# A change to a kernel

A Trainium2 kernel in raw Bass. Each change is traced through the code before it is run; then its result is given, and at the end why.

## The inputs

The reference program's inputs, by name, type and shape:

~~~text
x: float32 [8, 100, 512]
ctx_1024: float32 [8, 722, 512]
L0_attn_Wi: float32 [512, 512]
L0_attn_bi: float32 [512]
L0_attn_Wg: float32 [512, 512]
L0_attn_bg: float32 [512]
L0_attn_Wo: float32 [512, 512]
L0_attn_bo: float32 [512]
L0_xattn_gamma_media: float32 [512]
L0_xattn_beta_media: float32 [512]
L0_xattn_gamma_lat: float32 [512]
L0_xattn_beta_lat: float32 [512]
L0_xattn_Wq: float32 [512, 1024]
L0_xattn_bq: float32 [1024]
L0_xattn_Wkv: float32 [512, 2048]
L0_xattn_bkv: float32 [2048]
L0_xattn_Wo: float32 [1024, 512]
L0_xattn_bo: float32 [512]
L0_ffn_Wr: float32 [512, 8]
L0_ffn_br: float32 [8]
L0_ffn_W1: float32 [8, 512, 2048]
L0_ffn_W2: float32 [8, 2048, 512]
~~~

## The kernel

This version passes the check below. Parts that the changes do not touch are left out, as marked.

~~~python
from contextlib import ExitStack
import numpy as np
import concourse.bass as bass
from concourse import mybir
from concourse.alu_op_type import AluOpType as ALU
F32 = mybir.dt.float32
F32R = mybir.dt.float32r
I32 = mybir.dt.int32
ACT = mybir.ActivationFunctionType
AX = mybir.AxisListType.X
B, T, D = 8, 100, 512
MEDIA = 722
HEADS, DH = 8, 128
INNER = HEADS * DH
FFN, E = 2048, 8
P = 128
ND = D // P
NTOK = B * T
EPS = 1e-5
HALF = 4
HT = HALF * T
MC = -(-MEDIA // P)
KC = MC + 1
# ... lines 24 to 27 left out
KLAST = KEYS - (KC - 1) * P
DUP = P // 2
assert 0 < LAT0 < T and KLAST <= DUP
SH = [412, KEYS - 412]
ROWS = HEADS * T
RT = -(-ROWS // P)
RLAST = ROWS - (RT - 1) * P
# ... lines 35 to 37 left out
NOV = NTOK // TILE
NSLOT = E + NOV + 2
# ... lines 40 to 44 left out
NREC = 2 + E
# ... lines 46 to 59 left out
class Chain:
    def __init__(self, eng, sem):
        self.eng, self.sem, self.n, self.turn, self.per = eng, sem, 0, None, 0
    def add(self, ins):
        ins.then_inc(self.sem, 1)
        self.n += 1
        return ins
    def join(self):
        v = self.n if self.turn is None else self.turn * self.per + self.n
        self.eng.wait_ge(self.sem, v)
# ... lines 70 to 79 left out
        self.banks, self.read, self.begin, self.n, self.turn, self.per = banks, read, begin, 0, 0, 0
# ... lines 81 to 94 left out
class Memory:
# ... lines 96 to 109 left out
    def over(self, other, name, shape, dtype=F32, skip=0):
        at = self.where(other) + skip * 4
        return self.nc.alloc_sbuf_tensor_at(name, shape, dtype, offset=at)
def build(nc, a, out):
    mem = Memory(nc)
    ctx = ExitStack()
    def sem(name):
        return ctx.enter_context(nc.semaphore(name))
    bank = [ctx.enter_context(nc.psum_tensor(f"bank{k}", [P, 512], F32)) for k in range(8)]
# ... lines 119 to 125 left out
    d_tok = dram("scr_tokens", (NTOK + 1, D))
# ... lines 127 to 133 left out
    wr = mem("wr", [P, ND, E])
    raw_at = mem.at
    raw = mem("raw", [P, KC, D])
# ... lines 137 to 142 stand in the diff
    eid = mem("eid", [P, B, E])
    ones8 = mem("ones8", [P, E])
    inner = mem("inner", [P, E, B])
    sizes = mem("sizes", [P, NOV])
    tokv = mem("tokv", [P, B])
    iota = mem("iota", [P, P])
    before = mem("before", [P, P])
    ones = mem("ones", [P, P])
# ... lines 151 to 153 left out
    wv_l = mem.over(wv, "wv_l", [P, ND, INNER], F32R)
    qf = mem("qf", [P, HEADS, ND, T])
    base_b = base + 6 * ND * D * 4
    mem.at = base_b
# ... lines 158 to 171 left out
    zf = mem("zf", [P, HEADS, ND, T])
# ... lines 173 to 175 left out
    mvx = mem("mvx", [P, 2])
# ... lines 177 to 181 left out
    wo_h = mem.over(qf, "wo_h", [P, HEADS, D], F32R)
    wo = mem.over(xt_h, "wo", [P, HEADS, D])
    wo_l = mem.over(xt_h, "wo_l", [P, HEADS, D], F32R)
    zn = HALF * ND * T
    z_at = [(raw, 0), (raw, zn), (xt_h, HEADS * D), (qt_h, 0), (xn_h, 2 * HEADS * HT)]
    zr = [mem.over(t, f"zr{k}", [P, HALF, ND, T], skip=n) for k, (t, n) in enumerate(z_at)]
    z_l = [mem.over(t, f"z_l{k}", [P, HALF, ND, T], F32R, skip=n) for k, (t, n) in enumerate(z_at)]
    z_h = [mem.over(qt_h, f"z_h{k}", [P, HALF, ND, T], F32R, skip=(k + 1) * zn) for k in range(3)]
# ... lines 190 to 197 stand in the diff
    w3.append(mem("w3_2", [P, ND, D]))
    w3_h.append(mem("w3_h2", [P, ND, D], F32R))
    w3_l = [mem.over(w3[k], f"w3_l{k}", [P, ND, D], F32R) for k in range(3)]
    wk = mem.over(w3[0], "wk", [P, HEADS, D])
    wk_l = mem.over(w3[0], "wk_l", [P, HEADS, D], F32R)
    wk_h = mem.over(w3_h[0], "wk_h", [P, HEADS, D], F32R)
# ... lines 204 to 206 left out
    hs = mem("hs", [P, ND, NTOK])
    hs_h = mem("hs_h", [P, ND, NTOK], F32R)
    hs_l = mem.over(hs, "hs_l", [P, ND, NTOK], F32R)
    boa = mem.over(hs_h, "boa", [P, D])
    st = [mem.over(hs_h, f"st{k}", [P, HALF, ND, T], skip=k * HALF * ND * T) for k in range(2)]
    st += [mem.over(w3[2], f"st{k}", [P, HALF, ND, T], skip=(k - 2) * HALF * ND * T) for k in (2, 3)]
    st.append(mem.over(xh, "st4", [P, HALF, ND, T], skip=B * D - HALF * ND * T))
# ... lines 214 to 244 left out
    mem.at = base
    home = [mem.at + k * 4 * FC * 4 for k in range(16)]
    wsh, wsl = [], []
    for k, (high, low) in enumerate([(0, 1), (2, 3), (8, 13), (14, 15), (4, 5), (6, 7), (9, 10), (11, 12)]):
        mem.at = home[high]
        wsh.append(mem(f"wsh{k}", [P, 4, FC], F32R))
        mem.at = home[low]
        wsl.append(mem(f"wsl{k}", [P, 4, FC], F32R))
    assert home[-1] + 4 * FC * 4 <= mem.where(pt_h[0])
    stage = [mem.over(pt_h[0], f"stage{k}", [P, 4, FC], skip=k * 4 * FC) for k in range(4)]
    mem.at = mem.where(zf)
# ... lines 256 to 260 left out
    ohp = mem.over(x1b[0], "ohp", [P, B, P])
    mem.at = raw_at
    gat = mem("gat", [P, D])
    x3g = mem("x3g", [P, D])
    x2g = mem("x2g", [P, D])
    yo = mem("yo", [P, D])
# ... lines 267 to 276 stand in the diff
    eq = mem("eq", [P, B, E])
    kmx = mem("kmx", [P, B])
# ... lines 279 to 281 left out
    pin = mem("pin", [P, B])
# ... lines 283 to 286 left out
    ovc = mem("ovc", [P, E])
    upto = mem("upto", [P, E, B])
# ... lines 289 to 299 stand in the diff
    s_ca, s_wq, s_cc, s_zout = sem("s_ca"), sem("s_wq"), sem("s_cc"), sem("s_zout")
    s_dve, s_act, s_pool = sem("s_dve"), sem("s_act"), sem("s_pool")
    s_mva, s_rsa, s_xha, s_tpa, s_tea = sem("s_mva"), sem("s_rsa"), sem("s_xha"), sem("s_tpa"), sem("s_tea")
    s_wa, s_wah, s_wal, s_tha, s_hsh, s_hsl = (sem(n) for n in ("s_wa", "s_wah", "s_wal", "s_tha", "s_hsh", "s_hsl"))
    s_lnout, s_bkm, s_padq, s_padp = sem("s_lnout"), sem("s_bkm"), sem("s_padq"), sem("s_padp")
    s_wkh, s_wkl, s_qah, s_qal, s_qd = sem("s_wkh"), sem("s_wkl"), sem("s_qah"), sem("s_qal"), sem("s_qd")
    s_ugp, s_ugs, s_hsc, s_xr = sem("s_ugp"), sem("s_ugs"), sem("s_hsc"), sem("s_xr")
    s_op, s_x1, s_lnr, s_x1r = sem("s_op"), sem("s_x1"), sem("s_lnr"), sem("s_x1r")
    s_tpl, s_tel, s_qp, s_qe, s_out_a = sem("s_tpl"), sem("s_tel"), sem("s_qp"), sem("s_qe"), sem("s_out_a")
    s_qout = [sem(f"s_qout{k}") for k in range(5)]
    s_apart = sem("s_apart")
    s_rawz, s_lat = sem("s_rawz"), sem("s_lat")
    s_cp, s_ce, s_cout = sem("s_cp"), sem("s_ce"), sem("s_cout")
    s_raw = [sem("s_raw0"), sem("s_raw1")]
    s_mvr, s_rsr, s_ln = (sem(n) for n in ("s_mvr", "s_rsr", "s_ln"))
    s_qb, s_cq, s_cqfree, s_zd = (sem(n) for n in ("s_qb", "s_cq", "s_cqfree", "s_zd"))
    s_wvd, s_wvh, s_wvl, s_wod, s_woh, s_wol = (sem(n) for n in (
        "s_wvd", "s_wvh", "s_wvl", "s_wod", "s_woh", "s_wol"))
    s_zl = [sem(f"s_zl{k}") for k in range(5)]
    s_zh, s_zlo, s_vp, s_oth, s_otl, s_yd, s_x2 = (sem(n) for n in (
        "s_zh", "s_zlo", "s_vp", "s_oth", "s_otl", "s_yd", "s_x2"))
    s_x1l, s_x2out = [sem("s_x1l0"), sem("s_x1l1")], [sem("s_x2out0"), sem("s_x2out1")]
    s_tb, s_zb = sem("s_tb"), sem("s_zb")
    s_tread, s_zread = [sem("s_tread0"), sem("s_tread1")], [sem("s_zread0"), sem("s_zread1")]
# ... lines 324 to 333 stand in the diff
        "s_gat", "s_gfree", "s_x3g", "s_xtp", "s_xth", "s_xtl"))
    s_hp, s_gelu, s_htp, s_hth, s_htl, s_yp, s_yo, s_out, s_yofree = (sem(n) for n in (
        "s_hp", "s_gelu", "s_htp", "s_hth", "s_htl", "s_yp", "s_yo", "s_out", "s_yofree"))
    def bc(vec, n, parts=P):
        return vec.rearrange("(o n) -> o n", o=1).broadcast_to([parts, n])
    plan = [("S", 3), ("N", 2), ("PT", 1), ("S", 4), ("N", 3), ("B+", 0), ("Z", (0, 0)), ("PT", 2), ("N", 4), ("B+",
            1), ("S", 5), ("L+", 0), ("Z", (0, 1)), ("PT", 3), ("Z", (0, 2)), ("L+", 1), ("Z", (0, 3)), ("S", 6),
# ... lines 341 to 346 left out
    for what, k in plan:
        if what in ("T+", "Q+", "S+", "N+", "PT+"):
# ... lines 349 to 356 left out
    splits = {("Z", (0, 1)): [("WV", 0)], ("Z", (0, 2)): [("WV", 1)], ("Z", (0, 3)): [("WV", 2)],
              ("Z", (1, 0)): [("WV", 3)],
              ("PT", 6): [("U", 0)], ("Z", (2, 0)): [("U", 1), ("WO", 0)], ("Z", (2, 1)): [("U", 2), ("WO", 1)],
              ("Z", (2, 2)): [("WO", 2), ("WO", 3)]}
# ... lines 361 to 375 stand in the diff
    def rings():
        return Ring(tbank, s_tread, 0), Ring(zbank, s_zread, 1)
# ... lines 378 to 386 left out
        for what, k in events:
# ... lines 388 to 412 left out
        last = half * (HEADS + HEADS * ND) + HEADS + h * ND + ND - 1
# ... lines 414 to 421 left out
    def slots(eng, body, chain=None, per=0):
        eng.wait_ge(s_ctl, 1)
# ... lines 424 to 454 left out
    with ctx:
        block = ctx.enter_context(nc.Block())
        @block.sync
        def _(sp):
# ... lines 459 to 521 left out
            for half in range(2):
# ... lines 523 to 539 left out
                if not half:
# ... lines 541 to 547 left out
                    sp.dma_start(d_tok[NTOK:NTOK + 1, :], pr[0][0:1, 0:D]).then_inc(s_zout, 16)
# ... lines 549 to 552 left out
            sp.sem_inc(s_zd, 16)
# ... lines 554 to 558 left out
            def write_z(b):
                for k in range(2):
                    sp.wait_ge(s_zread[k], b * (ZB_USES // 2) + ZB_USES // 2 + 1)
                sp.dma_start(d_z[b], zf[:].rearrange("p h c t -> p (h c t)")).then_inc(s_zd, 16)
# ... lines 563 to 580 left out
            def finish(b):
                sp.wait_ge(s_x2, b + 1)
                sp.dma_start(d_tok[b * T:(b + 1) * T, :], x2b[b % 2][0:T, :]).then_inc(s_x2out[b % 2], 16)
# ... lines 584 to 631 left out
            sp.wait_ge(s_gat, 16)
# ... lines 633 to 635 left out
        def _(pool):
            ch = Chain(pool, s_pool)
            pool.memset(raw[:], 0.0).then_inc(s_rawz, 1)
            def inv_std(dst, var, n, parts, made, at, done, scale=0.0, plus=EPS):
# ... lines 640 to 648 left out
                pool.sem_inc(done, 1)
            def apart():
                pool.sem_inc(s_apart, 1)
# ... lines 652 to 654 left out
            for g in range(2):
                bs = slice(HALF * g, HALF * g + HALF)
# ... lines 657 to 662 left out
            def residuals(bs):
                pool.wait_ge(s_lnr, bs[-1] + 1)
                for b in bs:
                    pool.tensor_tensor(xin[0:T, b, :], xin[0:T, b, :], box[0:T, :], ALU.add).then_inc(s_x1r, 1)
                pool.wait_ge(s_x1r, bs[-1] + 1)
            for n, (what, g) in enumerate(stds):
                bs = slice(2 * g, 2 * g + 2)
# ... lines 670 to 674 left out
            def router_std(b):
                pool.wait_ge(s_mvx, b + 1)
                apart()
                ch.add(pool.tensor_copy(rec[0:T, b + 1, 0:1], mvx[0:T, 0:1]))
                ch.add(pool.tensor_scalar(rsx[0:T, 0:1], mvx[0:T, 1:2], EPS, 0.0, ALU.add, ALU.add))
                ch.join()
                ch.add(pool.tensor_tensor(rec[0:T, b + 1, 1:2], rsx[0:T, 0:1], phalf[0:T, 0:1], ALU.pow))
                ch.join()
                pool.sem_inc(s_rsx, 1)
# ... lines 684 to 691 left out
            pool.wait_ge(s_idx, 1)
            for k in range(2):
                pool.wait_ge(s_x2out[k], 16 * B // 2)
            pool.sem_inc(s_yofree, 1)
# ... lines 696 to 707 stand in the diff
                pool.wait_ge(s_yo, n + 2)
                apart()
                pool.indirect_dma_start(
                    out=out, out_offset=bass.IndirectOffsetOnAxis(ap=idc[:, 1:2], axis=0),
                    in_=yo[:], in_offset=None, bounds_check=NTOK - 1, oob_is_err=False).then_inc(s_out, 16)
                gather(n + 2)
                pool.wait_ge(s_out, n * 16 + 16)
                pool.sem_inc(s_yofree, 1)
# ... lines 716 to 718 left out
            pool.wait_ge(s_gat, last_slot * 16 + 48)
        @block.tensor
        def _(pe):
            def keep_running(dest, rows, n):
                for _ in range(n):
                    pe.matmul(dest[:], rows[:, 0:P], rows, start=True, stop=True)
# ... lines 725 to 775 left out
            def project(half, u, run):
# ... lines 777 to 788 left out
                for h in range(HEADS):
                    pe.wait_ge(s_wkl, h // 4 + 1)
                    pe.wait_ge(s_qal, half * HEADS + h + 1)
                    for dc in range(ND):
                        free_unit(pe, u - 4)
                        part = (slice(None), h, slice(dc * P, (dc + 1) * P))
# ... lines 795 to 814 left out
            def apart():
                pe.sem_inc(s_apart, 1)
            def run(b, events):
                for what, k in events:
# ... lines 819 to 867 left out
                    elif what == "Z":
# ... lines 869 to 877 left out
                        d = slice(dc * P, (dc + 1) * P)
# ... lines 879 to 884 left out
                    elif what == "D":
                        tb.all_read(pe)
                        tb.take()
                        pe.sem_inc(s_tb, 1)
            def finish(events):
                for what, k in events:
                    b = k
                    if what == "V":
                        half, h = divmod(k, HEADS)
                        if k == 0:
# ... lines 895 to 900 stand in the diff
                            pe, bank[k % 4][:, 0:HT].rearrange("p (b t) -> p b t", b=HALF),
                            [((wv_h[:, c, h * P:(h + 1) * P], wv_l[:, c, h * P:(h + 1) * P]),
                              (z_h[k % 3][:, :, c, :], z_l[k % 5][:, :, c, :])) for c in range(ND)], True, True
                            ).then_inc(s_vp, 1)
                    elif what == "Y":
                        half = b // HALF
                        cols = slice((b % HALF) * T, (b % HALF + 1) * T)
# ... lines 908 to 910 left out
                        else:
                            pe.wait_ge(s_x2, b - 1)
                        for h in range(HEADS):
                            pe.wait_ge(s_otl, half * HEADS + h + 1)
                            last = split_products(pe, zbank[b % 2][0:T, :],
# ... lines 916 to 936 stand in the diff
                tb.at(b, TB_USES, TB0)
                zb.at(b, ZB_USES, 0)
# ... lines 939 to 941 left out
            keep_running(bank[0], w3_h[2][:, 0, :], 3)
            latents(range(2, HALF))
            keep_running(bank[0], w3_h[2][:, 0, :], 4)
            queries(run)
            for s in s_zread:
                pe.sem_inc(s, 1)
            run(0, rest)
            pe.wait_ge(s_ce, 2)
# ... lines 950 to 968 stand in the diff
                    last = pe.transpose(bank[4][:, c * P:(c + 1) * P], x3g[:, c * P:(c + 1) * P], ident[:])
                last.then_inc(s_xtp, 1)
            def slot(n, e, last):
                for what, k in slot_plan:
                    if what == "X":
                        tokens(n + 1)
                    elif what == "M":
# ... lines 976 to 981 left out
                        split_products(
                            pe, bank[k % 2][:],
                            [((xg_h[:, c, :], xg_l[:, c, :]), (wsh[q][:, c, :], wsl[q][:, c, :]))
                             for c in range(ND)], True, True).then_inc(s_hp, 1)
                    elif what == "H":
# ... lines 987 to 991 left out
                    elif what == "O":
# ... lines 993 to 997 left out
                        last = split_products(
                            pe, bank[6][:],
                            [((ht_h[k % 2][:, c, :], ht_l[k % 2][:, c, :]),
# ... lines 1001 to 1007 stand in the diff
            def high_weight(k):
                act.wait_ge((s_w3 + [s_wq, s_wq])[k], 16)
                act.copy(weights_a(k, w3_h, wq_h), weights_a(k, w3, wq)).then_inc(s_wah, 1)
            for b in range(B):
# ... lines 1012 to 1014 left out
                act.copy(xa_h[:, :, b * T:(b + 1) * T], bank[b][:, 0:ND * T].rearrange("p (c t) -> p c t", c=ND)
# ... lines 1016 to 1019 left out
            def gates(e):
                if e >= 2:
                    act.wait_ge(s_hsc, e - 1)
                for w, dst in enumerate((ug, gg)):
                    for half in range(2):
                        n = 4 * e + 2 * w + half
                        act.wait_ge(s_ugp, n + 1)
                        act.activation(dst[e % 2][:, half * HT:(half + 1) * HT], bank[n % 4][:, 0:HT],
                                       (ACT.Identity, ACT.Sigmoid)[w], bias=ab[:, w, e:e + 1]).then_inc(s_ugs, 1)
            def high_states(e):
# ... lines 1030 to 1032 left out
                act.copy(hs_h[:, e, :], hs[:, e, :]).then_inc(s_hsh, 1)
# ... lines 1034 to 1041 left out
            for k in range(2):
                act.wait_ge(s_wk, 16)
                act.copy(wk_h[:, 4 * k:4 * k + 4, :], wk[:, 4 * k:4 * k + 4, :]).then_inc(s_wkh, 1)
# ... lines 1045 to 1050 left out
            def run(b, events):
                for what, k in events:
# ... lines 1053 to 1058 left out
                    elif what == "X":
                        if k < KC - 1:
                            act.copy(xn_h[:, k, :], raw[:, k, :]).then_inc(s_xnh, 1)
                        else:
                            act.copy(xn_h[0:DUP, k, :], raw[0:DUP, k, :])
                            act.copy(xn_l[:, k, :], raw[:, k, :]).then_inc(s_xnh, 1)
# ... lines 1065 to 1076 left out
                    elif what in "SE":
# ... lines 1078 to 1085 left out
                        o, tail = 4 * (k % 2), SH[1] - KLAST
# ... lines 1087 to 1117 left out
                    elif what == "WV":
                        act.wait_ge(s_wvd, 16)
                        act.copy(wv_h[:, k, :], wv[:, k, :]).then_inc(s_wvh, 1)
                    elif what == "WO":
                        act.wait_ge(s_wod, 16)
                        act.wait_ge(s_qread, B * 3 * ND)
                        act.copy(wo_h[:, 2 * k:2 * k + 2, :], wo[:, 2 * k:2 * k + 2, :]).then_inc(s_woh, 1)
                    elif what == "U":
                        high_unit(k)
            def high_unit(j):
# ... lines 1128 to 1130 left out
                act.copy(z_h[j % 3][:], zr[j % 5][:]).then_inc(s_zh, 1)
            def high_weights(e, q):
                act.wait_ge(s_w[q % 4], e * 32 + 16 * (q // 4) + 16)
                act.copy(wsh[q][:], stage[q % 4][:]).then_inc(s_wh, 1)
            def finish(events):
                for what, k in events:
                    if what == "V":
# ... lines 1138 to 1141 left out
                        act.activation(ot_h[:, h, :], bank[k % 4][:, 0:HT], ACT.Identity, bias=bv[:, h:h + 1]
                                       ).then_inc(s_oth, 1)
                    elif what == "U":
# ... lines 1145 to 1152 stand in the diff
            def batch(b, events):
                tb.at(b, TB_USES, TB0)
                zb.at(b, ZB_USES, 0)
# ... lines 1156 to 1158 left out
            for u, (what, half, h, dc) in enumerate(q_units):
# ... lines 1160 to 1167 left out
                elif by_act[u]:
# ... lines 1169 to 1174 left out
                    act.activation(st[k][:, :, dc, :], bank[u % 4][:, 0:HT].rearrange("p (b t) -> p b t", b=HALF),
                                   ACT.Identity, scale=float(DH) ** -0.5).then_inc(s_qe, 1)
# ... lines 1177 to 1180 left out
                if (what, h, dc) == ("k", HEADS - 1, ND - 1):
                    act.wait_ge(s_cp, half + 1)
                    act.activation(c8[0:HEADS, half, :], zbank[half][0:HEADS, 0:HT], ACT.Identity,
                                   scale=float(DH) ** -0.5).then_inc(s_ce, 1)
# ... lines 1185 to 1192 left out
            def tokens(n):
                act.wait_ge(s_xtp, n + 1)
                act.copy(xg_h[:], bank[4][:].rearrange("p (c t) -> p c t", c=ND)).then_inc(s_xth, 1)
            def slot(n, e, last):
                for what, k in slot_plan:
# ... lines 1198 to 1204 left out
                    elif what == "M":
                        act.wait_ge(s_hp, n * NF + k + 1)
                        act.activation(hid[k % 2][:], bank[k % 2][:], ACT.Gelu).then_inc(s_gelu, 1)
                    elif what == "H":
                        act.wait_ge(s_htp, n * NF + k + 1)
                        act.copy(ht_h[k % 2][:], bank[2 + k % 2][:].rearrange("p (c t) -> p c t", c=4)
# ... lines 1211 to 1217 stand in the diff
            tokens(0)
            slots(act, slot)
        @block.vector
        def _(dve):
# ... lines 1222 to 1226 left out
            def tally(s):
                ch.join()
                dve.sem_inc(s, 1)
            def rows_stats(turn, part):
                dve.wait_ge(s_raw[part], turn * 16 * (1 + part) + 16 * (1 + part))
                for c in range(part * MC // 2, (part + 1) * MC // 2):
# ... lines 1233 to 1237 left out
                dve.sem_inc(s_apart, 1)
# ... lines 1239 to 1242 left out
            def rows_norm(turn, part):
# ... lines 1244 to 1251 left out
                for c in chunks:
                    r = MLAST if c == MC - 1 else P
                    dve.scalar_tensor_tensor(raw[0:r, c, :], raw[0:r, c, :], rsr[0:r, c:c + 1], bm[0:r, :],
                                             ALU.mult, ALU.add).then_inc(s_ln, 1)
# ... lines 1256 to 1260 left out
            def low_rows(b, n, src, done):
                dve.wait_ge(s_tha, n + 1)
                part = (slice(None), slice(None), slice(b * T, (b + 1) * T))
# ... lines 1264 to 1277 left out
            def first_norm(half):
                dve.wait_ge(s_rsa, half + 1)
                for b in range(half * HALF, half * HALF + HALF):
                    dve.tensor_scalar(xh[0:T, b, :], xin[0:T, b, :], mva[0:T, 0, b, 0:1], rsa[0:T, 0, b:b + 1],
                                      ALU.subtract, ALU.mult).then_inc(s_xha, 1)
# ... lines 1283 to 1300 left out
            for e in range(ND):
# ... lines 1302 to 1308 left out
                dve.tensor_tensor_scan(hs[:, e, :], g[:], u[:], 0.0, ALU.mult, ALU.add).then_inc(s_hsc, 1)
# ... lines 1310 to 1320 left out
            for what, g in norms:
                bs = range(2 * g, 2 * g + 2)
                if what == "A":
                    for b in bs:
# ... lines 1325 to 1328 left out
                        dve.sem_inc(s_x1, 1)
# ... lines 1330 to 1334 left out
                    if g == 3:
                        for k in range(2):
                            dve.wait_ge(s_wkh, k + 1)
                            part = (slice(None), slice(4 * k, 4 * k + 4), slice(None))
                            low(wk_l[part], wk[part], wk_h[part]).then_inc(s_wkl, 1)
                elif what == "C":
                    dve.wait_ge(s_rsa, stds.index(("A", g)) + 3)
# ... lines 1342 to 1345 left out
                    for b in bs:
                        dve.scalar_tensor_tensor(xh[0:T, b, :], xh[0:T, b, :], rsa[0:T, 1, b:b + 1], bl[0:T, :],
                                                 ALU.mult, ALU.add).then_inc(s_lnr, 1)
# ... lines 1349 to 1365 left out
            def low_weights(e, q):
                dve.wait_ge(s_wh, e * NW + q + 1)
                low(wsl[q][:], stage[q % 4][:], wsh[q][:]).then_inc(s_wl, 1)
            def run(b, events):
                for what, k in events:
# ... lines 1371 to 1388 left out
                    elif what == "S":
# ... lines 1390 to 1393 left out
                        else:
                            for half in range(2):
                                dve.wait_ge(s_slc, b * 2 + half + 1)
                                part = (slice(0, RLAST), slice(0, SH[half]))
# ... lines 1398 to 1417 left out
                    elif what == "PT":
# ... lines 1419 to 1421 left out
                        for chunks in (range(0, 4), range(4, KC)):
# ... lines 1423 to 1425 left out
                            part = (slice(None), slice(chunks[0], chunks[0] + n), slice(col, col + r))
                            low(pt_l[w % 2][part], t[:, 0:n * P].rearrange("p (c q) -> p c q", c=n)[:, :, 0:r],
                                pt_h[w % 2][part]).then_inc(read, 1)
                    elif what == "Z":
                        zb.take()
                    elif what == "D":
                        _, read, n = tb.take()
                        dve.wait_ge(s_tb, n)
                        dve.sem_inc(read, 1)
# ... lines 1435 to 1437 left out
                    elif what == "WO":
                        dve.wait_ge(s_woh, k + 1)
                        part = (slice(None), slice(2 * k, 2 * k + 2), slice(None))
                        low(wo_l[part], wo[part], wo_h[part]).then_inc(s_wol, 1)
                    elif what == "U":
                        low_unit(k)
                    elif what == "X":
                        dve.wait_ge(s_xnh, b * KC + k + 1)
                        part = (slice(DUP if k == KC - 1 else 0, P), k, slice(None))
                        low(xn_l[part], raw[part], (xn_l if k == KC - 1 else xn_h)[part]).then_inc(s_xnl, 1)
                    elif what == "B":
                        rows_stats(b, k)
                    elif what == "L":
# ... lines 1451 to 1454 left out
            def finish(events):
                for what, k in events:
                    b = k
                    if what == "V":
                        dve.wait_ge(s_oth, k + 1)
                        h = k % HEADS
                        dve.scalar_tensor_tensor(ot_l[:, h, :], bank[k % 4][:, 0:HT], bv[:, h:h + 1],
                                                 ot_h[:, h, :].bitcast(F32), ALU.add, ALU.subtract).then_inc(s_otl, 1)
                    elif what == "U":
                        low_unit(k)
                    elif what == "A":
                        dve.wait_ge(s_yd, b + 1)
# ... lines 1467 to 1491 stand in the diff
            def batch(b, events):
                tb.at(b, TB_USES, TB0)
# ... lines 1494 to 1496 left out
            for u, (what, half, h, dc) in enumerate(q_units):
                if what == "q" and half:
                    low_queries(half, h)
                if (what, half, h) == ("q", 1, HEADS - 1):
# ... lines 1501 to 1504 left out
                    tally(s_padq)
                elif what == "k":
                    k, uses = stage_of(half, h)
                    if not by_act[u]:
# ... lines 1509 to 1513 left out
                        dve.tensor_scalar(st[k][:, :, dc, :], bank[u % 4][:, 0:HT].rearrange("p (b t) -> p b t", b=HALF),
                                          float(DH) ** -0.5, None, ALU.mult).then_inc(s_qd, 1)
                    if dc == ND - 1:
                        run(0, early.get((half, h), []))
                        if not half and h >= HALF:
                            low_rows(h, B + h, tbank[h % 2], s_tel)
            dve.wait_ge(s_cp, 2)
            ch.add(dve.memset(xn_h[DUP:P, KC - 1, :].bitcast(F32), 0.0))
            tally(s_padp)
            run(0, rest)
            batches(dve, batch, ch, DVE_B)
            finish(tail)
            t = slice(0, T)
            be = "p b e -> p (b e)"
            lg = rec[t, 1:B + 1, 2:NREC]
            ch.add(dve.reduce_max(lmx[t, :], lg, AX))
            tally(s_lm)
            ch.add(dve.tensor_tensor(eq[t], lg, lmx[t].unsqueeze(2).broadcast_to([T, B, E]), ALU.is_ge))
            ch.join()
            ch.add(dve.tensor_tensor(eq[t].rearrange(be), eq[t].rearrange(be), desc[t].rearrange(be), ALU.mult))
            ch.join()
            ch.add(dve.reduce_max(kmx[t, :], eq[t], AX))
# ... lines 1536 to 1541 stand in the diff
            ch.join()
            ch.add(dve.tensor_tensor(tmp[t], bank[0][t, 0:B * E].rearrange("p (b e) -> p b e", e=E),
                                     upto[t].rearrange("p e b -> p b e"), ALU.add))
            ch.add(dve.tensor_tensor(cmp_[:], upto[:, :, B - 1].unsqueeze(1).broadcast_to([P, NOV, E]),
                                     sizes[:].unsqueeze(2).broadcast_to([P, NOV, E]), ALU.is_gt))
            ch.join()
            ch.add(dve.tensor_tensor(tmp[t], tmp[t], oh[t], ALU.mult))
# ... lines 1549 to 1552 left out
            ch.add(dve.tensor_tensor(cmr[t], rank[t].unsqueeze(1).broadcast_to([T, NOV, B]),
                                     sizes[t].unsqueeze(2).broadcast_to([T, NOV, B]), ALU.is_ge))
            ch.join()
            ch.add(dve.reduce_sum(jt[t, :], cmr[t].rearrange("p j b -> p b j"), AX))
            ch.add(dve.tensor_tensor_scan(ove[:], ones8[:], ovc[:], 0.0, ALU.mult, ALU.add))
            ch.join()
            ch.add(dve.tensor_tensor(ovb[:], ove[:], ovc[:], ALU.subtract))
            ch.add(dve.tensor_tensor(slot_of[:, 1, :], ove[:], eid[:, 0, :], ALU.add))
# ... lines 1561 to 1603 stand in the diff
                low(xg_l[:], bank[4][:].rearrange("p (c t) -> p c t", c=ND), xg_h[:]).then_inc(s_xtl, 1)
            def slot(n, e, last):
                for what, k in slot_plan:
# ... lines 1607 to 1617 left out
                    elif what == "H":
# ... lines 1619 to 1672 left out
~~~

## The check

Each version is built for the chip and then run in the instruction-level simulator with its race detector on. The run must end, and the outputs must be finite and agree with the reference within bounds. A version can fail by a data race, a semaphore race, a deadlock, NaN or inf, wrong values, a read of memory that it has not written, or a refusal by the build. The simulator fills memory that was never written with NaN and refuses most reads of bytes that still belong to an earlier tile.

## Change 1, to the kernel above

~~~diff
--- before.py
+++ after.py
@@ -137,6 +137,7 @@
     mvr = mem("mvr", [P, MC, 2])
     rsr = mem("rsr", [P, MC])
     brb = mem("brb", [P, E])
+    ncs = mem("ncs", [P, E])
     rec = mem("rec", [P, B + 1, NREC])
     str_ = mem("str_", [P, MC, 6])
     desc = mem("desc", [P, B, E])
@@ -190,8 +191,8 @@
     ot_h = mem.over(xn_h, "ot_h", [P, HEADS, HT], F32R)
     ot_l = mem.over(xn_h, "ot_l", [P, HEADS, HT], F32R, skip=HEADS * HT)
     x2b = [mem.over(zf, f"x2b{k}", [P, D], skip=k * D) for k in range(2)]
-    x3b = [mem.over(zf, f"x3b{k}", [P, D], skip=(2 + k) * D) for k in range(2)]
-    x3t = [mem.over(zf, f"x3t{k}", [P, ND, T], skip=4 * D + k * ND * T) for k in range(2)]
+    x2t = [mem.over(zf, f"x2t{k}", [P, ND, T], skip=4 * D + k * ND * T) for k in range(2)]
+    lgt = mem.over(zf, "lgt", [P, E], skip=4 * D + 2 * ND * T)
     mem.at = base
     w3 = [mem(f"w3_{k}", [P, ND, D]) for k in range(2)]
     w3_h = [mem(f"w3_h{k}", [P, ND, D], F32R) for k in range(2)]
@@ -267,10 +268,10 @@
     hid = [mem(f"hid{k}", [P, FC]) for k in range(2)]
     assert mem.at <= mem.where(mvr)
     mem.at = tables_at
-    cur = mem("cur", [P, 4])
+    cur = mem("cur", [P, 3])
     pg = mem("pg", [P, 1])
     idx = mem("idx", [P, NSLOT], I32)
-    sm = mem("sm", [P, NSLOT, 4])
+    sm = mem("sm", [P, NSLOT, 3])
     idc = mem("idc", [P, 2], I32)
     ctl = mem("ctl", [P, 2, E], I32)
     lmx = mem("lmx", [P, B])
@@ -289,11 +290,12 @@
     ove = mem("ove", [P, E])
     ovb = mem("ovb", [P, E])
     slot_of = mem("slot_of", [P, 2, E])
-    vals = mem("vals", [P, B, 4])
+    vals = mem("vals", [P, B, 3])
     ohs = mem("ohs", [P, B, NSLOT])
+    ohi = mem("ohi", [P, B, NSLOT])
     assert mem.at <= mem.where(zf)
     mem.at = end_b
-    ohv = mem("ohv", [P, B, 4, NSLOT])
+    ohv = mem("ohv", [P, B, 3, NSLOT])
     s_x = [sem(f"s_xin{b}") for b in range(B)]
     s_w3 = [sem(f"s_w3_{k}") for k in range(3)]
     s_id, s_wk, s_calm = sem("s_id"), sem("s_wk"), sem("s_calm")
@@ -324,10 +326,10 @@
     s_hi, s_xnh, s_xnl, s_s, s_nb, s_exp, s_p, s_qread = (sem(n) for n in (
         "s_hi", "s_xnh", "s_xnl", "s_s", "s_nb", "s_exp", "s_p", "s_qread"))
     s_slc = sem("s_slc")
-    s_mvx, s_rsx, s_x3, s_xtb, s_x3t, s_lp, s_lr = (sem(n) for n in (
-        "s_mvx", "s_rsx", "s_x3", "s_xtb", "s_x3t", "s_lp", "s_lr"))
-    s_lm, s_gate, s_oh, s_rk, s_ohv, s_tp, s_idx, s_ctl = (sem(n) for n in (
-        "s_lm", "s_gate", "s_oh", "s_rk", "s_ohv", "s_tp", "s_idx", "s_ctl"))
+    s_mvx, s_rsx, s_csp, s_cs, s_xtb, s_x2t, s_lp, s_lr = (sem(n) for n in (
+        "s_mvx", "s_rsx", "s_csp", "s_cs", "s_xtb", "s_x2t", "s_lp", "s_lr"))
+    s_lm, s_gate, s_oh, s_rk, s_ohi, s_ohv, s_tp, s_idx, s_ctl = (sem(n) for n in (
+        "s_lm", "s_gate", "s_oh", "s_rk", "s_ohi", "s_ohv", "s_tp", "s_idx", "s_ctl"))
     s_w = [sem(f"s_w{k}") for k in range(4)]
     s_wh, s_wl = sem("s_wh"), sem("s_wl")
     s_gat, s_gfree, s_x3g, s_xtp, s_xth, s_xtl = (sem(n) for n in (
@@ -361,15 +363,16 @@
     for event in plan:
         if event[0][-1] != "+":
             last_plan += [event] + splits.get(event, [])
-    tail = [("V", 0), ("U", 3), ("V", 1), ("U", 4), ("V", 2), ("U", 5), ("V", 3), ("U", 6), ("V", 4), ("U", 7),
+    tail = [("V", 0), ("C", 0), ("U", 3), ("V", 1), ("U", 4), ("V", 2), ("U", 5), ("V", 3), ("U", 6), ("V", 4), ("U", 7),
             ("V", 5), ("U", 8), ("V", 6), ("U", 9), ("V", 7), ("U", 10),
-            ("Y", 0), ("A", 0), ("M", 0), ("Y", 1), ("A", 1), ("T", 0), ("M", 1), ("Y", 2), ("A", 2), ("L", 0),
-            ("T", 1), ("M", 2), ("Y", 3), ("A", 3), ("L", 1), ("T", 2), ("M", 3),
-            ("V", 8), ("U", 11), ("L", 2), ("V", 9), ("U", 12), ("T", 3), ("V", 10), ("U", 13), ("L", 3),
+            ("Y", 0), ("A", 0), ("B", 0), ("Y", 1), ("A", 1), ("B", 1), ("T", 0), ("Y", 2), ("A", 2), ("L", 0),
+            ("B", 2), ("T", 1), ("Y", 3), ("A", 3), ("L", 1), ("B", 3), ("T", 2),
+            ("V", 8), ("U", 11), ("L", 2), ("T", 3), ("V", 9), ("U", 12), ("V", 10), ("U", 13), ("L", 3),
             ("V", 11), ("U", 14), ("V", 12), ("U", 15), ("V", 13), ("V", 14), ("V", 15),
-            ("Y", 4), ("A", 4), ("M", 4), ("H", 0), ("Y", 5), ("A", 5), ("T", 4), ("M", 5), ("H", 1),
-            ("Y", 6), ("A", 6), ("L", 4), ("T", 5), ("M", 6), ("H", 2), ("Y", 7), ("A", 7), ("L", 5), ("T", 6),
-            ("M", 7), ("L", 6), ("T", 7), ("L", 7)]
+            ("Y", 4), ("A", 4), ("B", 4), ("H", 0), ("Y", 5), ("A", 5), ("B", 5), ("T", 4), ("H", 1),
+            ("Y", 6), ("A", 6), ("L", 4), ("B", 6), ("T", 5), ("H", 2), ("Y", 7), ("A", 7), ("L", 5), ("T", 6),
+            ("B", 7), ("T", 7), ("L", 6), ("L", 7)]
+    rbank = [bank[4], bank[5], bank[4], bank[5], bank[4], bank[5], bank[0], bank[1]]
     HI_USES = KC + ND + 2 * RT
     s_pair = [(bank[0], bank[1]), (bank[2], bank[3])]
     tbank, zbank = (bank[4], bank[5]), (bank[6], bank[7])
@@ -696,12 +699,16 @@
             def gather(n):
                 if not isinstance(n, int) or n > 0:
                     pool.wait_ge(s_gfree, n)
-                ch.add(pool.tensor_copy(idc[:, 0:1], idx[:, bass.ds(n, 1)]))
-                ch.join()
+                if isinstance(n, int):
+                    rows = idx[:, n:n + 1]
+                else:
+                    ch.add(pool.tensor_copy(idc[:, 0:1], idx[:, bass.ds(n, 1)]))
+                    ch.join()
+                    rows = idc[:, 0:1]
                 apart()
                 pool.indirect_dma_start(
                     out=gat[:], out_offset=None, in_=d_tok,
-                    in_offset=bass.IndirectOffsetOnAxis(ap=idc[:, 0:1], axis=0)).then_inc(s_gat, 16)
+                    in_offset=bass.IndirectOffsetOnAxis(ap=rows, axis=0)).then_inc(s_gat, 16)
             def slot(n, e, last):
                 ch.add(pool.tensor_copy(idc[:, 1:2], idx[:, bass.ds(n, 1)]))
                 ch.join()
@@ -895,6 +902,8 @@
                             pe.wait_ge(s_exp, B * RT)
                             pe.wait_ge(s_wvl, ND)
                         pe.wait_ge(s_zlo, k + 1)
+                        if k == 3:
+                            pe.wait_ge(s_cs, 1)
                         if k >= 4:
                             pe.wait_ge(s_otl, k - 3)
                         split_products(
@@ -916,21 +925,22 @@
                                                   [((ot_h[:, h, cols], ot_l[:, h, cols]), (wo_h[:, h, :], wo_l[:, h, :]))],
                                                   h == 0, h == HEADS - 1)
                         last.then_inc(s_yd, 1)
+                    elif what == "C":
+                        for c in range(ND):
+                            last = pe.matmul(bank[3][:, 0:E], ones[:], wr[:, c, :], start=c == 0, stop=c == ND - 1)
+                        last.then_inc(s_csp, 1)
                     elif what == "T":
-                        if b == B - 1:
-                            pe.wait_ge(s_wh, 1)
-                            keep_running(bank[3], wsh[0][:, 0, :], 6)
-                        pe.wait_ge(s_x3, b + 1)
-                        if b >= 2:
+                        pe.wait_ge(s_x2, b + 1)
+                        if 2 <= b < 6:
                             pe.wait_ge(s_lr, b - 1)
                         for c in range(ND):
-                            last = pe.transpose(tbank[b % 2][:, c * T:(c + 1) * T], x3b[b % 2][0:T, c * P:(c + 1) * P],
+                            last = pe.transpose(rbank[b][:, c * T:(c + 1) * T], x2b[b % 2][0:T, c * P:(c + 1) * P],
                                                 ident[0:T, 0:T])
                         last.then_inc(s_xtb, 1)
                     elif what == "L":
-                        pe.wait_ge(s_x3t, b + 1)
+                        pe.wait_ge(s_x2t, b + 1)
                         for c in range(ND):
-                            last = pe.matmul(tbank[b % 2][0:T, ND * T:ND * T + E], x3t[b % 2][:, c, :], wr[:, c, :],
+                            last = pe.matmul(rbank[b][0:T, ND * T:ND * T + E], x2t[b % 2][:, c, :], wr[:, c, :],
                                              start=c == 0, stop=c == ND - 1)
                         last.then_inc(s_lp, 1)
             def batch(b, events):
@@ -950,19 +960,26 @@
             batches(pe, batch)
             pe.wait_ge(s_cc, 16 * N_CC)
             finish(tail)
+            pe.wait_ge(s_wh, 1)
             keep_running(bank[3], wsh[0][:, 0, :], 7)
             pe.wait_ge(s_oh, 1)
             ohf = oh[0:T, :, :].rearrange("p b e -> p (b e)")
             pe.matmul(bank[0][0:T, 0:B * E], before[0:T, 0:T], ohf, start=True, stop=True)
             pe.matmul(bank[1][:, 0:B * E].rearrange("p (e b) -> p e b", e=E), ones[0:T, :],
                       oh[0:T, :, :].rearrange("p b e -> p e b"), start=True, stop=True).then_inc(s_rk, 1)
-            keep_running(bank[3], wsh[0][:, 0, :], 22)
+            keep_running(bank[3], wsh[0][:, 0, :], 16)
+            for b in range(B):
+                if b % HALF == 0:
+                    pe.wait_ge(s_ohi, b // HALF + 1)
+                last = pe.matmul(bank[2][:, 0:NSLOT], ohp[0:T, b, :], ohi[0:T, b, :], start=b == 0, stop=b == B - 1)
+            last.then_inc(s_tp, 1)
+            keep_running(bank[3], wsh[0][:, 0, :], 3)
             pe.wait_ge(s_ohv, 1)
             for b in range(B):
-                last = pe.matmul(bank[2][:, 0:4 * NSLOT], ohp[0:T, b, :], ohv[0:T, b, :, :].rearrange("p v s -> p (v s)"),
+                last = pe.matmul(bank[5][:, 0:3 * NSLOT], ohp[0:T, b, :], ohv[0:T, b, :, :].rearrange("p v s -> p (v s)"),
                                  start=b == 0, stop=b == B - 1)
             last.then_inc(s_tp, 1)
-            keep_running(bank[3], wsh[0][:, 0, :], 28)
+            keep_running(bank[3], wsh[0][:, 0, :], 12)
             def tokens(n):
                 pe.wait_ge(s_x3g, n + 1)
                 for c in range(ND):
@@ -1001,7 +1018,7 @@
                               (wsh[q][:, c, :], wsl[q][:, c, :])) for c in range(4)], k == 0, k == NF - 1)
                         last.then_inc(s_yp, 1)
             tokens(0)
-            keep_running(bank[3], wsh[0][:, 0, :], 4)
+            keep_running(bank[3], wsh[0][:, 0, :], 5)
             slots(pe, slot)
         @block.scalar
         def _(act):
@@ -1145,8 +1162,8 @@
                         high_unit(k)
                     elif what == "T":
                         act.wait_ge(s_xtb, k + 1)
-                        act.copy(x3t[k % 2][:], tbank[k % 2][:, 0:ND * T].rearrange("p (c t) -> p c t", c=ND)
-                                 ).then_inc(s_x3t, 1)
+                        act.copy(x2t[k % 2][:], rbank[k][:, 0:ND * T].rearrange("p (c t) -> p c t", c=ND)
+                                 ).then_inc(s_x2t, 1)
                     elif what == "H":
                         act.wait_ge(s_vp, 2 * HEADS)
                         high_weights(0, k)
@@ -1211,7 +1228,7 @@
                                  ).then_inc(s_hth, 1)
             high_weights(0, 3)
             act.wait_ge(s_lm, 1)
-            act.activation(vals[0:T, :, 3], lmx[0:T, :], ACT.Sigmoid).then_inc(s_gate, 1)
+            act.activation(vals[0:T, :, 2], lmx[0:T, :], ACT.Sigmoid).then_inc(s_gate, 1)
             act.wait_ge(s_yd, B)
             for q in range(4, NW):
                 high_weights(0, q)
@@ -1467,25 +1484,32 @@
                         dve.wait_ge(s_x1l[b % 2], b // 2 * 16 + 16)
                         if b >= 2:
                             dve.wait_ge(s_x2out[b % 2], b // 2 * 16)
+                            dve.wait_ge(s_xtb, b - 1)
                         else:
                             dve.wait_ge(s_zd, 16 * (B + 2))
                         ch.add(dve.tensor_tensor(x2b[b % 2][0:T, :], zbank[b % 2][0:T, :], x1b[b % 2][0:T, :], ALU.add))
                         ch.join()
                         dve.sem_inc(s_x2, 1)
+                    elif what == "B":
                         ch.add(dve.bn_stats(stx[0:T, :], x2b[b % 2][0:T, :]))
                         ch.join()
-                        dve.sem_inc(s_apart, 1)
+                        if b > 0:
+                            dve.wait_ge(s_rsx, b)
                         ch.add(dve.bn_aggr(mvx[0:T, :], stx[0:T, :]))
                         tally(s_mvx)
-                    elif what == "M":
-                        dve.wait_ge(s_rsx, b + 1)
-                        ch.add(dve.tensor_scalar(x3b[b % 2][0:T, :], x2b[b % 2][0:T, :], mvx[0:T, 0:1],
-                                                 rec[0:T, b + 1, 1:2], ALU.subtract, ALU.mult))
-                        tally(s_x3)
+                    elif what == "C":
+                        dve.wait_ge(s_csp, 1)
+                        dve.tensor_scalar(ncs[:], bank[3][:, 0:E], -1.0, None, ALU.mult).then_inc(s_cs, 1)
                     elif what == "L":
                         dve.wait_ge(s_lp, b + 1)
-                        ch.add(dve.tensor_tensor(rec[0:T, b + 1, 2:NREC], tbank[b % 2][0:T, ND * T:ND * T + E],
-                                                 brb[0:T, :], ALU.add))
+                        dve.wait_ge(s_rsx, b + 1)
+                        if b == 0:
+                            dve.wait_ge(s_cs, 1)
+                        ch.add(dve.scalar_tensor_tensor(lgt[0:T, :], ncs[0:T, :], rec[0:T, b + 1, 0:1],
+                                                        rbank[b][0:T, ND * T:ND * T + E], ALU.mult, ALU.add))
+                        ch.join()
+                        ch.add(dve.scalar_tensor_tensor(rec[0:T, b + 1, 2:NREC], lgt[0:T, :], rec[0:T, b + 1, 1:2],
+                                                        brb[0:T, :], ALU.mult, ALU.add))
                         tally(s_lr)
                     elif what == "H":
                         low_weights(0, k)
@@ -1536,6 +1560,7 @@
             ch.join()
             ch.add(dve.tensor_tensor(oh[t], desc[t], kmx[t].unsqueeze(2).broadcast_to([T, B, E]), ALU.is_equal))
             tally(s_oh)
+            ch.add(dve.tensor_copy(vals[t, :, 0:2], rec[t, 1:B + 1, 0:2]))
             dve.wait_ge(s_rk, 1)
             ch.add(dve.tensor_tensor_scan(upto[:].rearrange("p e b -> p (e b)"), inner[:].rearrange("p e b -> p (e b)"),
                                           bank[1][:, 0:B * E], 0.0, ALU.mult, ALU.add))
@@ -1561,43 +1586,49 @@
             ch.add(dve.scalar_tensor_tensor(pin[t, :], jt[t, :], -float(TILE), rank[t, :], ALU.mult, ALU.add))
             ch.join()
             ch.add(dve.tensor_tensor(slot_of[:, 0, :], ovb[:], eid[:, 0, :], ALU.add))
-            ch.add(dve.tensor_tensor(ohp[t], iota[t].unsqueeze(1).broadcast_to([T, B, P]),
-                                     pin[t].unsqueeze(2).broadcast_to([T, B, P]), ALU.is_equal))
+            def positions(part):
+                bs = slice(part * HALF, (part + 1) * HALF)
+                ch.add(dve.tensor_tensor(ohp[t, bs, :], iota[t].unsqueeze(1).broadcast_to([T, HALF, P]),
+                                         pin[t, bs].unsqueeze(2).broadcast_to([T, HALF, P]), ALU.is_equal))
+            positions(0)
             ch.join()
             ch.add(dve.tensor_tensor(tmp[t], oh[t], slot_of[t, 0:1, :].broadcast_to([T, B, E]), ALU.mult))
             ch.join()
             ch.add(dve.reduce_sum(pb[t, :], tmp[t], AX))
             ch.join()
             ch.add(dve.tensor_tensor(pb[t, :], pb[t, :], jt[t, :], ALU.add))
-            ch.add(dve.tensor_copy(vals[t, :, 0], tokv[t, :]))
-            ch.add(dve.tensor_copy(vals[t, :, 1:3], rec[t, 1:B + 1, 0:2]))
             ch.join()
             ch.add(dve.tensor_tensor(ohs[t], iota[t, 0:NSLOT].unsqueeze(1).broadcast_to([T, B, NSLOT]),
                                      pb[t].unsqueeze(2).broadcast_to([T, B, NSLOT]), ALU.is_equal))
             ch.join()
+            ch.add(dve.tensor_tensor(ohi[t], ohs[t], tokv[t].unsqueeze(2).broadcast_to([T, B, NSLOT]), ALU.mult))
+            tally(s_ohi)
+            positions(1)
+            tally(s_ohi)
             dve.wait_ge(s_gate, 1)
-            ch.add(dve.tensor_tensor(ohv[t], ohs[t].unsqueeze(2).broadcast_to([T, B, 4, NSLOT]),
-                                     vals[t].unsqueeze(3).broadcast_to([T, B, 4, NSLOT]), ALU.mult))
+            ch.add(dve.tensor_tensor(ohv[t], ohs[t].unsqueeze(2).broadcast_to([T, B, 3, NSLOT]),
+                                     vals[t].unsqueeze(3).broadcast_to([T, B, 3, NSLOT]), ALU.mult))
             tally(s_ohv)
+            dve.wait_ge(s_tp, 1)
+            ch.add(dve.tensor_scalar(idx[:], bank[2][:, 0:NSLOT], float(NTOK), None, ALU.add))
+            tally(s_idx)
             ch.add(dve.tensor_copy(ctl[:], slot_of[:]))
             tally(s_ctl)
             low_weights(0, 3)
-            dve.wait_ge(s_tp, 1)
-            ch.add(dve.tensor_scalar(idx[:], bank[2][:, 0:NSLOT], float(NTOK), None, ALU.add))
-            tally(s_idx)
+            dve.wait_ge(s_tp, 2)
             ch.add(dve.tensor_copy(sm[:].rearrange("p s v -> p v s"),
-                                   bank[2][:, 0:4 * NSLOT].rearrange("p (v s) -> p v s", v=4)))
+                                   bank[5][:, 0:3 * NSLOT].rearrange("p (v s) -> p v s", v=3)))
             ch.join()
             dve.sem_inc(s_yo, 1)
             def norm_tokens(n):
                 ch.add(dve.tensor_copy(cur[:], sm[:, bass.ds(n, 1), :].rearrange("p o v -> p (o v)")))
                 ch.join()
                 dve.wait_ge(s_gat, n * 16 + 16)
-                ch.add(dve.tensor_scalar(x3g[:], gat[:], cur[:, 1:2], cur[:, 2:3], ALU.subtract, ALU.mult))
+                ch.add(dve.tensor_scalar(x3g[:], gat[:], cur[:, 0:1], cur[:, 1:2], ALU.subtract, ALU.mult))
                 tally(s_x3g)
             def keep_tokens(n):
                 ch.add(dve.tensor_copy(x2g[:], gat[:]))
-                ch.add(dve.tensor_copy(pg[:], cur[:, 3:4]))
+                ch.add(dve.tensor_copy(pg[:], cur[:, 2:3]))
                 tally(s_gfree)
             def split_tokens(n):
                 dve.wait_ge(s_xth, n + 1)
~~~

### Trace

1. Hunks in order, facts only.
- `ncs [P,E]` (32 bytes per partition) is added before `rec`.
- `x3b`/`x3t` go. `x2t[k]` takes the old `x3t` place in `zf`, and `lgt` sits at float 4*512+2*400 = 2848.
- `cur`, `sm`, `vals` and `ohv` shrink from 4 to 3 values. `ohi [P,B,NSLOT]` is new.
- Semaphores: `s_x3`, `s_x3t` go; `s_csp`, `s_cs`, `s_x2t`, `s_ohi` come.
- `tail`: "C" is new, "M" becomes "B", and T/L are reordered. `rbank` sends T/L 6 and 7 to banks 0 and 1.
- Pool `gather` with an int index reads `idx` directly.
- PE: V3 waits `s_cs`; C sums columns into bank 3; T transposes `x2b`; L uses `x2t`; routing matmuls go to bank 2 (`ohi`) and bank 5 (`ohv`); `keep_running` counts change.
- ACT: the copy goes to `x2t`; the gate goes to `vals[...,2]`.
- DVE: A, B, C, L are rewritten, `positions` is split, and `idx` comes before `ctl`.

2. Space and placement. `lgt` ends at float 2856; `zf` holds 8*4*100 = 3200, so it fits. Is its last reader finished? A(0) waits `s_zd, 16*(B+2)`, which covers the `d_z` stores out of `zf`, and `lgt` is written later on the same DVE queue. The tables change by small amounts: `ohi` adds 8*NSLOT floats, `sm` gives back NSLOT, `vals` 8 and `cur` 1, a few hundred bytes. The bound `assert mem.at <= mem.where(zf)` has left-out terms, so the total cannot be formed.

3. C and bank 3. Does C overwrite scores that are still being read? PE runs it after V0, whose waits include `s_exp, B * RT`, so the last exp reads of the score banks are done. DVE C waits `s_csp, 1`, reads `bank[3][:, 0:E]` and increments `s_cs`. The first V to use bank 3 is k=3, with `pe.wait_ge(s_cs, 1)`. On DVE, C stands between V0 and U3. V0 there waits `s_oth >= 1`, which needs only PE V0 and ACT. No cycle forms.

4. Operands of C. `wr` is read earlier than before, but `pe.wait_ge(s_cc, 16 * N_CC)` stands directly before `finish(tail)`. Which loads count there is left out. The writer of `ones` is also left out. Earlier its use followed `s_oh`; now it follows V0, after `s_zlo` and `s_wvl` from DVE. All 128 partitions of `ones` are now read, where before it was `ones[0:T, :]`. The printed lines show neither a gap nor a full write here, so this stays a residual risk.

5. The algebra. Raw L gives x2·wr. `lgt = ncs*rec[...,0] + raw`, with `ncs` minus the column sum and `rec[...,0]` the mean. Then `lgt*rec[...,1] + brb` is rstd*(x2·wr − mean*colsum) + bias, equal to the former normalise-then-project. Each `scalar_tensor_tensor` has at most one PSUM tensor, which VectorE allows. `ch.join()` stands between the two, and `tally(s_lr)` ends each L before the next rewrites `lgt`.

6. `mvx` and `x2b` reuse. B(b) waits `s_rsx, b` before `bn_aggr`, so Pool has read the previous `mvx`. L(b) waits `s_rsx, b+1`. Does A(b) overwrite `x2b` under a transpose? It waits `s_xtb, b - 1`: for b=2 that is 1, T0 done; for b=7 it is 6, T5 done. B(b-2) is ahead of A(b) on DVE in every trip (B0 before A2, B5 before A7) and ends in a tally.

7. Deadlock by order. PE: Y0 Y1 T0 Y2 L0 T1 Y3 L1 T2 V8 L2 T3 … Y4 Y5 T4 Y6 L4 T5 Y7 L5 T6 T7 L6 L7. A2 needs T0, issued before Y2. A3 needs T1, before Y3. A5 needs T3, long before. A6 needs T4, before Y6. A7 needs T5, before Y7. T2 needs `s_lr >= 1`: DVE L0 follows A2. T3 needs 2, L1 after A3. T5 needs 4, L3 between V10 and V11. ACT H1 follows T4, which needs only A4; DVE H1 follows A5 and B5. DVE H2 follows L4, while ACT H2 follows T5, which needs A5 and L3. All advance.

8. Banks 0 and 1 for T6, T7, which skip the `s_lr` wait. Last users are V12 and V13. Y4 waits `s_otl, half*HEADS+h+1` up to 16, and DVE V waits `s_oth`, so both readers are done. Is `x2t[0]` still read by L4 when ACT T6 writes? L4 precedes T6 on PE; the Trainium skill's TensorE page states that matmuls start and complete in program order, so `s_xtb = 7` covers L4. T7 after L5 is the same. Within a bank, L waits `s_x2t` before writing where ACT read, and T2..T5 wait `s_lr` before DVE's bank is rewritten.

9. Routing matmuls. `s_oh` follows L7, so `bank[0]`, `bank[1]` and `bank[5]` have been read. For `ohi`, b=0 waits 1 and b=4 waits 2; DVE tallies 1 after `positions(0)` and `ohi`, 2 after `positions(1)`. The second half writes `ohp[t, 4:8]` while PE reads `0:4`: disjoint bytes. `idx` reads bank 2 after `s_tp >= 1`, while PE writes bank 5 and bank 3: no bank shared. `sm` reads bank 5 after `s_tp >= 2`. PE raises `s_tp` twice in order, so the first wait has one meaning.

10. Cycle check there. DVE before `s_tp` waits `s_gate`; ACT gives it after `s_lm`, earlier on DVE. The first `s_tp` needs only `s_ohi`. `low_weights(0, 3)` waits on ACT `high_weights(0, 3)`, already ahead of the gate. It closes.

11. Column renumbering. `vals` is mean, rstd, gate; `ohv` keeps (v s); `sm` unpacks with v=3; `cur[:,0:1]`, `1:2` and `2:3` match. The `vals` copy follows `tally(s_oh)` and is joined before `ohv`. ACT writes only column 2, waited by `s_gate`. `tokv` now enters through `ohi`, and `idx` adds NTOK as before.

12. Pool gather. With an int index, one `ch.add` and its join go; the index source is `idx`, guarded by `pool.wait_ge(s_idx, 1)`. Inside `slot`, if n is the loop value, `n + 2` is no int and the two adds per turn stay; the body of `slots` is left out. `gat` is overwritten in the `raw` area only after V has consumed it.

13. Weighing. No printed access lacks an order, no wait lacks a producer, and values agree. The riskiest new access is ACT T6/T7 rewriting `x2t` and PE reusing banks 0 and 1 without `s_lr`; PE order and Y4's `s_otl` wait close it. The unseen writer of `ones` remains. The forecast is a pass.

Verdict before the run: it passes the check (chance of passing: 83 in 100).

### Result

The version passed the check. It also gave the right result on a Trainium2 chip.

## Why change 1 passed

A near version read memory that it had not written, or went out of bounds:

~~~text
RuntimeError: Attempt to read data for sbuf tensor sm_210 (id: 167) accessed memory that's potentially conflicting with
  - pr0_89 (line 103, 
~~~

From that version to this one:

~~~diff
--- before.py
+++ after.py
@@ -269,8 +269,8 @@
     assert mem.at <= mem.where(mvr)
     mem.at = tables_at
-    cur = mem("cur", [P, 4])
+    cur = mem("cur", [P, 3])
     pg = mem("pg", [P, 1])
     idx = mem("idx", [P, NSLOT], I32)
-    sm = mem("sm", [P, NSLOT, 4])
+    sm = mem("sm", [P, NSLOT, 3])
     idc = mem("idc", [P, 2], I32)
     ctl = mem("ctl", [P, 2, E], I32)
@@ -1494,5 +1494,6 @@
                         ch.add(dve.bn_stats(stx[0:T, :], x2b[b % 2][0:T, :]))
                         ch.join()
-                        dve.wait_ge(s_rsx, b)
+                        if b > 0:
+                            dve.wait_ge(s_rsx, b)
                         ch.add(dve.bn_aggr(mvx[0:T, :], stx[0:T, :]))
                         tally(s_mvx)
@@ -1616,5 +1617,5 @@
             low_weights(0, 3)
             dve.wait_ge(s_tp, 2)
-            ch.add(dve.tensor_copy(sm[:, :, 1:4].rearrange("p s v -> p v s"),
+            ch.add(dve.tensor_copy(sm[:].rearrange("p s v -> p v s"),
                                    bank[5][:, 0:3 * NSLOT].rearrange("p (v s) -> p v s", v=3)))
             ch.join()
@@ -1624,9 +1625,9 @@
                 ch.join()
                 dve.wait_ge(s_gat, n * 16 + 16)
-                ch.add(dve.tensor_scalar(x3g[:], gat[:], cur[:, 1:2], cur[:, 2:3], ALU.subtract, ALU.mult))
+                ch.add(dve.tensor_scalar(x3g[:], gat[:], cur[:, 0:1], cur[:, 1:2], ALU.subtract, ALU.mult))
                 tally(s_x3g)
             def keep_tokens(n):
                 ch.add(dve.tensor_copy(x2g[:], gat[:]))
-                ch.add(dve.tensor_copy(pg[:], cur[:, 3:4]))
+                ch.add(dve.tensor_copy(pg[:], cur[:, 2:3]))
                 tally(s_gfree)
             def split_tokens(n):
~~~

The place that could most easily break is the slot table `sm`. It is now filled from three values per slot, `bank[5][:, 0:3 * NSLOT]`, and no longer from four. It stays right because `sm` is `[P, NSLOT, 3]` and one copy writes all of it: `ch.add(dve.tensor_copy(sm[:].rearrange("p s v -> p v s"),`. The later read, `sm[:, bass.ds(n, 1), :]`, takes whole rows of three, every one written.

The near version kept `sm` at four values and wrote only `sm[:, :, 1:4]`. Column 0 was never written under that name, yet the read into `cur` still took the full row. Those bytes had last belonged to another tensor, and the message says so: reading `sm_210` accessed memory potentially conflicting with `pr0_89`. The reading instruction is not printed; it is likely the copy into `cur`. The rule comes from the stated check and the message: most reads of bytes that still belong to an earlier tile are refused, and this one was.

The reads of `cur` moved with the layout: `cur[:, 0:1]`, `cur[:, 1:2]` and `cur[:, 2:3]` are mean, rstd and gate. The guard `if b > 0:` before `dve.wait_ge(s_rsx, b)` also differs; it only drops a wait for zero, and the message does not concern it.

The trace in hindsight. The forecast was right. Step 11 decided it: it matched `vals`, `ohv`, `sm` and `cur` at three columns. It checked the numbering and the order of the `vals` writes, and did not say that the copy writes every byte of `sm` that the `cur` read takes, which is the near version's fault. Step 13 named `x2t` and banks 0 and 1 as the riskiest access, whereas the near fault lay in `sm`.

One traced step is false in a detail: step 7 says that T4 needs only A4, but `if 2 <= b < 6:` makes T4 also wait `s_lr` for 3, which is L2. L2 stands earlier in `tail`, so the conclusion of step 7 holds.

Step 4 left open the writers of `ones` and the loads behind `s_cc`, whose lines are left out; the pass settles both for the simulator, and the right result on the chip supports it. Step 2's space total and step 12's body of `slots` also rested on left-out lines; the build and run settle them.

To carry over. When a change drops a column from a packed table, check that the write covers every byte the whole-row read still takes, and that each column index moved with the layout.
